# A change to a kernel

A Trainium2 kernel in Tile. Each change is traced through the code before it is run; then its result is given, and at the end why.

## The inputs

From the reference program:

~~~python
kernel_name = 'mk_seq_preln_d2_jaxref_r4_0e266a'
~~~

The reference program's inputs, by name, type and shape:

~~~text
L0_attn_x: float32 [1, 4096, 256]
L0_attn_Wk: float32 [64, 256]
L0_attn_Wv: float32 [64, 256]
L0_attn_Wq: float32 [64, 256]
L0_attn_fast_alpha: float32 []
L0_attn_slow_alpha: float32 []
L0_attn_nm_w1: float32 [128, 64]
L0_attn_nm_b1: float32 [128]
L0_attn_nm_w2: float32 [64, 128]
L0_attn_nm_b2: float32 [64]
L0_attn_ir_w1: float32 [64, 256]
L0_attn_ir_b1: float32 [64]
L0_attn_ir_w2: float32 [1, 64]
L0_attn_ir_b2: float32 [1]
L0_attn_pw: float32 [3, 256]
L0_attn_Wo: float32 [256, 64]
L0_attn_norm_w: float32 [64]
L0_ffn_w_router: float32 [256, 8]
L0_ffn_w1: float32 [8, 256, 1024]
L0_ffn_b1: float32 [8, 1024]
L0_ffn_w2: float32 [8, 1024, 256]
L0_ffn_b2: float32 [8, 256]
L1_attn_time_decay: float32 [256]
L1_attn_time_first: float32 [256]
L1_attn_W_tm: float32 [256, 768]
L1_attn_g1: float32 [256]
L1_attn_b1: float32 [256]
L1_attn_tmk: float32 [1, 1, 256]
L1_attn_tmv: float32 [1, 1, 256]
L1_attn_tmr: float32 [1, 1, 256]
L1_attn_W_cm: float32 [256, 1024]
L1_attn_W_cp: float32 [1024, 256]
L1_attn_g2: float32 [256]
L1_attn_b2: float32 [256]
L1_attn_cmk: float32 [1, 1, 256]
L1_attn_cmr: float32 [1, 1, 256]
L1_ffn_w1_w: float32 [1024, 256]
L1_ffn_w1_s: float32 [1024]
L1_ffn_w2_w: float32 [1024, 256]
L1_ffn_w2_s: float32 [1024]
L1_ffn_h1_w: float32 [1024, 1024]
L1_ffn_h1_s: float32 [1024]
L1_ffn_h2_w: float32 [1024, 1024]
L1_ffn_h2_s: float32 [1024]
L1_ffn_w3_w: float32 [256, 1024]
L1_ffn_w3_s: float32 [256]
~~~

## The kernel

This version passes the check below. Parts that the changes do not touch are left out, as marked.

~~~python
from contextlib import ExitStack
import concourse.bass as bass
import concourse.tile as tile
from concourse import mybir
from concourse.masks import make_identity
from concourse._compat import with_exitstack
F32 = mybir.dt.float32
I32 = mybir.dt.int32
F32R = mybir.dt.float32r
AF = mybir.ActivationFunctionType
ALU = mybir.AluOpType
AX = mybir.AxisListType
P = 128
S = 4096
D = 256
DS = 64
FF = 1024
NE = 8
TB = 512
# ... lines 20 to 23 left out
SL = 256
NSLOT = 2 * S // SL + NE - 1
LN_EPS = 1e-5
# ... lines 27 to 31 left out
for _name, _w in [
    ("alpha", 2), ("ir_b1", 1), ("ir_b2", 1), ("nm_b1", 1), ("nm_b2", 1), ("norm_w", 1),
    ("b1e", NE * FF // P), ("wd", 2), ("wu", 2), ("g1", 2), ("b1", 2), ("g2", 2), ("b2", 2),
    ("tm", 6), ("cmk", 2), ("cmr", 2), ("s1", 8), ("s2", 8), ("sh1", 8), ("sh2", 8), ("s3", D),
# ... lines 36 to 40 left out
def mk_seq_kernel(ctx: ExitStack, tc: tile.TileContext, a: dict, out: bass.AP):
    nc = tc.nc
    const = ctx.enter_context(tc.tile_pool(name="const", bufs=1))
    ps = ctx.enter_context(tc.tile_pool(name="ps", bufs=1, space=bass.MemoryType.PSUM))
    def psa(shape, name):
        return ps.tile(shape, F32, tag="a", name=name, bufs=3)
    def psb(shape, name):
        return ps.tile(shape, F32, tag="b", name=name, bufs=3)
    def psc(shape, name):
        return ps.tile(shape, F32, tag="c", name=name, bufs=1)
    vec = const.tile([P, NV], F32, name="vec")
    ident = const.tile([P, P], F32, name="ident")
    eps5 = const.tile([P, 1], F32, name="eps5")
# ... lines 54 to 56 left out
    moe_c = ctx.enter_context(tc.tile_pool(name="moe_c", bufs=1))
# ... lines 58 to 60 left out
    for b in range(NB):
        xb = ac.tile([P, NT, D], F32, tag=f"x{b}", name=f"x{b}")
        X.append(xb)
# ... lines 64 to 69 left out
    def col(name, i=0, rows=P):
        o, _ = _COLS[name]
        return vec[:rows, o + i : o + i + 1]
    def cols(name):
        o, w = _COLS[name]
        return vec[:, o : o + w]
    make_identity(nc, ident)
    nc.gpsimd.memset(eps5, LN_EPS)
# ... lines 78 to 85 left out
    for o, nm in ((0, "WkT"), (DS, "WqT"), (2 * DS, "WvT"), (3 * DS, "pwT")):
# ... lines 87 to 97 left out
    w_o = ac.tile([DS, D], F32, name="w_o")
# ... lines 99 to 104 left out
    def interleave(*streams):
        live = list(streams)
        while live:
            for x in list(live):
                for _ in range(x[1]):
                    if next(x[0], "end") == "end":
                        live.remove(x)
                        break
    def layernorm(pool, srcs, dst, nm):
        n = len(srcs)
        st = pool.tile([P, n, 6], F32, tag="ln_st", name=f"{nm}_st")
        mv = pool.tile([P, n, 2], F32, tag="ln_mv", name=f"{nm}_mv")
        rs = pool.tile([P, n], F32, tag="ln_rs", name=f"{nm}_rs")
        for i, s in enumerate(srcs):
            nc.vector.bn_stats(out=st[:, i, :], in_=s)
            nc.vector.bn_aggr(out=mv[:, i, :], in_=st[:, i, :])
        sd = pool.tile([P, n], F32, tag="ln_sd", name=f"{nm}_sd")
        nc.scalar.activation(sd, mv[:, :, 1], AF.Sqrt, bias=eps5)
        nc.vector.reciprocal(rs, sd)
        for i, s in enumerate(srcs):
            nc.vector.tensor_scalar(
                dst[:, i, :], s, mv[:, i, 0:1], rs[:, i : i + 1], ALU.subtract, ALU.mult
            )
    def to_features(src, nt, evac, nm):
        for c in range(2):
            pt = psa([P, nt * P], f"{nm}_pt{c}")
            for i in range(nt):
                nc.tensor.transpose(
                    pt[:, i * P : (i + 1) * P], src[:, i, c * P : (c + 1) * P], ident
                )
            evac(c, pt)
    x1_d = dram.tile([S, D], F32, name="x1_d")
    x2_d = dram.tile([S, D], F32, name="x2_d")
    xe_d = dram.tile([NE * S, D], F32, name="xe_d")
    ys_d = dram.tile([NSLOT * SL, D], F32, name="ys_d")
    NF = FF // P
    FFW = (
        ("w1r", "w1T", 2, FF), ("w2r", "w2T", 2, FF), ("h1r", "h1T", NF, FF), ("h2r", "h2T", NF, FF),
        ("w3r", "w3T", NF, D),
    )
    a1 = ctx_a.enter_context(tc.tile_pool(name="a1", bufs=1))
    a2 = ctx_a.enter_context(tc.tile_pool(name="a2", bufs=2))
    al = cols("alpha")
# ... lines 148 to 180 left out
    before = ac.tile([P, NE, NE], F32, name="before")
# ... lines 182 to 187 left out
    def l0_project(b, z):
        xn = a1.tile([P, NT, D], F32, tag="xn", name=f"xn_{b}")
        layernorm(a2, [X[b][:, i, :] for i in range(NT)], xn, f"ln0_{b}")
        xnT = a1.tile([P, 2, TB], F32, tag="xnT", name=f"xnT_{b}")
        to_features(xn, NT, lambda c, pt: nc.scalar.copy(xnT[:, c, :], pt), f"xnT_{b}")
        yield
        pj = a2.tile([P, NT, PJ], F32, tag="pj", name=f"pj_{b}", bufs=3)
        for g in range(2):
            pp = psb([P, 2, D], f"pp_{b}_{g}")
            for j in range(2):
                i = 2 * g + j
                for c in range(2):
                    nc.tensor.matmul(
                        pp[:, j, :PJ], xnT[:, c, i * P : (i + 1) * P], w_pj[:, c, :],
                        start=(c == 0), stop=(c == 1),
                    )
            nc.scalar.copy(pj[:, 2 * g : 2 * g + 2, :], pp[:, :, :PJ])
        z["v"] = pj[:, :, 2 * DS : 3 * DS]
        yield
        pv = psa([DS, TB], f"pv_{b}")
        for c in range(2):
            nc.tensor.matmul(
                pv, w_pj[:, c, 2 * DS : 3 * DS], xnT[:, c, :], start=(c == 0), stop=(c == 1)
            )
        vT = a1.tile([DS, TB], F32, tag="vT", name=f"vT_{b}")
        nc.vector.tensor_copy(vT, pv)
        yield
        pi = psb([DS, TB], f"pi_{b}")
        for c in range(2):
            nc.tensor.matmul(pi, w_ir1[:, c, :], xnT[:, c, :], start=(c == 0), stop=(c == 1))
        hi = a1.tile([DS, TB], F32, tag="hi", name=f"hi_{b}")
        nc.scalar.activation(hi, pi, AF.Gelu, bias=col("ir_b1", rows=DS))
# ... lines 220 to 223 left out
        nc.scalar.activation(hn, ph, AF.Gelu, bias=col("nm_b1"))
        yield
        pn = psb([DS, TB], f"pn_{b}")
        nc.tensor.matmul(pn, w_nm2, hn, start=True, stop=True)
        nuT = a1.tile([DS, TB], F32, tag="nuT", name=f"nuT_{b}", bufs=3)
        nc.vector.tensor_scalar(nuT, pn, col("nm_b2", rows=DS), None, ALU.add)
# ... lines 230 to 237 left out
        nc.vector.tensor_scalar(us, pz, col("ir_b2"), 0.0, ALU.add, ALU.is_gt)
# ... lines 239 to 244 left out
        nc.scalar.activation(nr, nr, AF.Sqrt)
        nc.vector.tensor_scalar(nr, nr, 1e-12, None, ALU.max)
        rn = a2.tile([P, NT, 2], F32, tag="rn", name=f"rn_{b}")
        nc.vector.reciprocal(rn, nr)
# ... lines 249 to 272 left out
        nc.vector.tensor_tensor(pr, lg, bcast(mx.unsqueeze(2), [P, NT, 3]), ALU.subtract)
# ... lines 274 to 277 left out
        nc.vector.reciprocal(rsm, sm)
# ... lines 279 to 294 left out
    def l0_chunks(b, group, z):
        us = {}
        z["chunks"] = us
        for i in group:
            t = f"{b}_{i}"
            pk = psa([DS, 3 * P], f"pk_{t}")
            for g in range(3):
                nc.tensor.transpose(pk[:, g * P : (g + 1) * P], z["ku"][:, i, g, :], ident)
            kT = a2.tile([DS, 3 * P], F32, tag="kT", name=f"kT_{t}")
            nc.scalar.copy(kT, pk)
# ... lines 305 to 308 left out
            pg = psb([P, 3, P], f"pg_{t}")
# ... lines 310 to 320 left out
            nc.scalar.copy(B, pB)
            us[i] = dict(qT=qT, G=G, A=A, B=B, AR=None)
            yield
        for j in range(7):
            for i in group:
# ... lines 326 to 334 left out
                if 0 < j < 5:
                    pA = psb([P, 2, 2, P], f"pA{j}_{t}")
# ... lines 337 to 342 left out
                else:
                    pA = psb([P, 2, P], f"pA{j}_{t}")
# ... lines 345 to 350 left out
                if j < 6:
# ... lines 352 to 355 left out
                    nc.scalar.copy(us[i]["B"], pB)
                if j < 5:
                    nc.scalar.copy(AN[:, :, 0, :], pAA)
# ... lines 359 to 367 left out
        for i in group:
# ... lines 369 to 375 left out
            nc.scalar.copy(dT, pT)
# ... lines 377 to 404 left out
    def l0_finish(b, z, pP):
        pd = a1.tile([P, NT, DS], F32, tag="pd", name=f"pd_{b}")
        nc.vector.tensor_reduce(pd, pP.rearrange("p i f d -> p i d f"), AX.X, ALU.add)
        nc.vector.scalar_tensor_tensor(pd, pd, 0.5, z["v"], ALU.mult, ALU.subtract)
# ... lines 409 to 438 left out
        pn = psb([P, NT, DS], f"pns_{b}")
        for i in range(NT):
            nc.tensor.transpose(pn[:, i, :], ns[:, i * P : (i + 1) * P], ident[:DS, :DS])
        on = a1.tile([P, NT, DS], F32, tag="on", name=f"on_{b}")
# ... lines 443 to 448 left out
        nc.scalar.activation(rm, rm, AF.Sqrt, bias=eps6, scale=1.0 / DS)
        rr = a2.tile([P, NT], F32, tag="rr", name=f"rr_{b}")
        nc.vector.reciprocal(rr, rm)
        nc.vector.tensor_tensor(o, o, bcast(rr.unsqueeze(2), [P, NT, DS]), ALU.mult)
# ... lines 453 to 457 left out
        nc.vector.tensor_scalar(oT, po, col("norm_w", rows=DS), None, ALU.mult)
        yield
        for g in range(2):
            px = psb([P, 2, D], f"px_{b}_{g}")
# ... lines 462 to 469 left out
    gate = moe_c.tile([P, 2, TT], F32, name="gate")
# ... lines 471 to 473 left out
    zero = ac.tile([P, 8 * D], F32, name="zero")
# ... lines 475 to 497 left out
    def route(b):
        xn = a2.tile([P, NT, D], F32, tag="xr", name=f"xr_{b}")
        layernorm(a2, [X[b][:, i, :] for i in range(NT)], xn, f"ln1_{b}")
# ... lines 501 to 503 left out
        xT = a1.tile([P, 2, TB], F32, tag="xrT", name=f"xrT_{b}")
        to_features(xn, NT, lambda c, pt: nc.scalar.copy(xT[:, c, :], pt), f"xr_{b}")
        yield
        pl = psb([P, NT, NE], f"pl_{b}")
        for i in range(NT):
            for c in range(2):
                nc.tensor.matmul(
                    pl[:, i, :], xT[:, c, i * P : (i + 1) * P], w_rt[:, c, :],
# ... lines 512 to 516 left out
        nc.vector.tensor_tensor(pr, pl, bcast(mx.unsqueeze(2), [P, NT, NE]), ALU.subtract)
# ... lines 518 to 521 left out
        nc.vector.reciprocal(rsm, sm)
# ... lines 523 to 538 left out
        bs = slice(b * NT, (b + 1) * NT)
# ... lines 540 to 542 left out
        pc = psb([P, 2, NT, NE], f"pc_{b}")
# ... lines 544 to 559 left out
        for q in range(2):
            for i in range(NT):
                t = b * NT + i
                send(
                    nc.gpsimd.indirect_dma_start(
                        out=xe_d,
                        out_offset=bass.IndirectOffsetOnAxis(ap=placei[:, q, t : t + 1], axis=0),
                        in_=xn[:, i, :], in_offset=None,
# ... lines 568 to 580 left out
    flag = moe_c.tile([P, 1], F32, name="flag")
    flagi = moe_c.tile([1, 1], I32, name="flagi")
    FFP = [(nm, src, j, CH // n, n) for nm, src, k, n in FFW for j in range(0, k, CH // n)]
    odd = ac.tile([P, len(FFP)], F32, name="odd")
    waiting = []
# ... lines 586 to 588 left out
    def ff_check(parts):
        for q in parts:
            nm, src, j, kc, n = FFP[q]
            t = a2.tile([P, kc, n], F32, tag="fft", name=f"fft_{q}")
            nc.sync.dma_start(
                out=t, in_=a[src][j * P : (j + kc) * P, :].rearrange("(c p) n -> p c n", p=P)
# ... lines 595 to 599 left out
            nc.gpsimd.tensor_tensor(t, t, r.bitcast(F32), ALU.subtract)
            waiting.append((q, t.rearrange("p c n -> p (c n)")))
# ... lines 602 to 605 left out
    def l0_chain(b, z):
        for g in range(0, NT, GR):
            yield from l0_chunks(b, range(g, g + GR), z)
            if g == 0:
                z["W"] = a2.tile([P, NT, 2, DS], F32, tag="W", name=f"W_{b}")
                z["pP"] = ps.tile([P, NT, 2, DS], F32, tag="p", name=f"pP_{b}", bufs=1)
# ... lines 612 to 619 left out
    for k in range(NB + 2):
        streams = []
        if k >= 2:
            streams.append((l0_tail(k - 2, zs[k - 2]), 1))
        if 1 <= k <= NB:
            streams.append((l0_chain(k - 1, zs[k - 1]), 2))
        if k < NB:
            streams.append((l0_project(k, zs[k]), 1))
        if k >= 1:
            streams.append((ff_check(range((k - 1) * 3, min(k * 3, len(FFP)))), 1))
# ... lines 630 to 641 left out
    expi = moe_c.tile([P, NSLOT], I32, name="expi")
    yi = moe_c.tile([P, 2, TT], I32, name="yi")
    offi = moe_c.tile([P, NSLOT], I32, name="offi")
    with tc.tile_pool(name="tab", bufs=1) as tab:
        n_of = tab.tile([P, NE], F32, name="n_of")
        nc.vector.tensor_tensor(n_of, run, ebase, ALU.subtract)
# ... lines 648 to 681 left out
        nc.vector.scalar_tensor_tensor(to, first_e, float(SL), ebase, ALU.mult, ALU.subtract)
# ... lines 683 to 691 left out
    rw = ctx_r.enter_context(tc.tile_pool(name="rw", bufs=1))
    moe_stack = ExitStack()
    mw = moe_stack.enter_context(tc.tile_pool(name="mw", bufs=3))
    mt = moe_stack.enter_context(tc.tile_pool(name="mt", bufs=2))
    OB1 = _COLS["b1e"][0]
    def slot_up(s):
        on = mybir.EngineType
# ... lines 699 to 702 left out
        xg = mt.tile([P, NS2, D], F32, tag="xg", name=f"xg_{s}", bufs=3)
# ... lines 704 to 710 left out
        b1 = mw.tile([P, NF], F32, tag="b1", name=f"b1_{s}")
        nc.sync.dma_start(out=b1, in_=a["vecs"][:, bass.ds(e * NF + OB1, NF)])
        w2 = mw.tile([P, NF, D], F32, tag="w2", name=f"w2_{s}")
# ... lines 714 to 716 left out
        b2 = mw.tile([P, D], F32, tag="b2", name=f"b2_{s}")
        nc.sync.dma_start(out=b2, in_=a["b2"][bass.ds(e, 1), :].to_broadcast([P, D]))
        pt = psa([P, 2, SL], f"pxg_{s}")
        for c in range(2):
            for i in range(NS2):
                nc.tensor.transpose(
                    pt[:, c, i * P : (i + 1) * P], xg[:, i, c * P : (c + 1) * P], ident
                )
        xT = mt.tile([P, 2, SL], F32, tag="xT", name=f"xgT_{s}")
        nc.vector.tensor_copy(xT, pt)
        hT = mt.tile([P, NF, SL], F32, tag="hT", name=f"hT_{s}")
        for h in range(NF):
            ph = psa([P, SL], f"peh_{s}_{h}")
            for c in range(2):
                nc.tensor.matmul(
                    ph, w1[:, c, h * P : (h + 1) * P], xT[:, c, :],
                    start=(c == 0), stop=(c == 1),
                )
            nc.scalar.activation(
                hT[:, h, :], ph, AF.Gelu_apprx_tanh, bias=b1[:, h : h + 1]
            )
        return w2, b2, hT
    def slot_down(s, w2, b2, hT):
        y = mt.tile([P, NS2, D], F32, tag="y", name=f"y_{s}")
        for i in range(NS2):
            px = psb([P, D], f"peo_{s}_{i}")
            for h in range(NF):
                nc.tensor.matmul(
                    px, hT[:, h, i * P : (i + 1) * P], w2[:, h, :],
                    start=(h == 0), stop=(h == NF - 1),
                )
            nc.vector.tensor_tensor(y[:, i, :], px, b2, ALU.add)
        nc.sync.dma_start(
            out=ys_d[s * SL : (s + 1) * SL, :].rearrange("(i p) d -> p i d", p=P), in_=y
        )
    held = None
    for s in range(NSLOT):
        now = slot_up(s)
        if s == 2:
            w_tm = load_rows(rw, "w_tm", a["W_tm"])
            w_cm = load_rows(rw, "w_cm", a["W_cm"])
            w_cp = load_rows(rw, "w_cp", a["W_cp"])
        if held is not None:
            slot_down(s - 1, *held)
        held = now
    slot_down(NSLOT - 1, *held)
    moe_stack.close()
# ... lines 764 to 769 stand in the diff
        return ps.tile(shape, F32, tag="p", name=name, bufs=1)
    def mixing(own, early, turn, done):
        cc = own.enter_context(tc.tile_pool(name="cc", bufs=1))
        c1 = own.enter_context(tc.tile_pool(name="c1", bufs=1))
        c2 = own.enter_context(tc.tile_pool(name="c2", bufs=2))
        omt = cc.tile([P, 6], F32, name="omt")
        nc.vector.tensor_scalar(omt, cols("tm"), -1.0, 1.0, ALU.mult, ALU.add)
        omk = cc.tile([P, 2], F32, name="omk")
        nc.vector.tensor_scalar(omk, cols("cmk"), -1.0, 1.0, ALU.mult, ALU.add)
        omr = cc.tile([P, 2], F32, name="omr")
        nc.vector.tensor_scalar(omr, cols("cmr"), -1.0, 1.0, ALU.mult, ALU.add)
        carry = {}
        for nm, start in (("m", NEG_INF), ("s", 0.0), ("bb", NEG_INF), ("aa", 0.0)):
            carry[nm] = cc.tile([P, 2, 1], F32, name=f"carry_{nm}")
            nc.gpsimd.memset(carry[nm], start)
        st = {"xaT": None, "x2T": None}
        def fetch(n, z):
            if n == 0:
                z["x"] = cc.tile([P, NI, D], F32, name="xt_0")
            else:
                z["x"] = c2.tile([P, NI, D], F32, tag="x", name=f"xt_{n}", bufs=5)
            nc.sync.dma_start(out=z["x"], in_=tokens(x1_d, n))
            yg = z["yg"] = c1.tile([P, 2, NI, D], F32, tag="yg", name=f"yg_{n}")
            for q in range(2):
                for i in range(NI):
                    t = n * NI + i
                    nc.gpsimd.indirect_dma_start(
                        out=yg[:, q, i, :], out_offset=None, in_=ys_d,
                        in_offset=bass.IndirectOffsetOnAxis(ap=yi[:, q, t : t + 1], axis=0),
                    )
        def stats(srcs, nm, part):
            n = len(srcs)
            sb = c2.tile([P, n, 6], F32, tag=f"st_{part}", name=f"{nm}_st")
            mv = c2.tile([P, n, 2], F32, tag=f"mv_{part}", name=f"{nm}_mv")
# ... lines 804 to 815 stand in the diff
            for i, x in enumerate(srcs):
                nc.vector.tensor_scalar(
# ... lines 818 to 831 stand in the diff
                for i in range(NI):
                    t = n * NI + i
# ... lines 834 to 864 stand in the diff
                y = c1.tile([P, 2, TC], F32, tag=f"kvr{j}", name=f"kvr_{n}_{j}")
                for h in range(2):
                    xm = c2.tile([P, TC], F32, tag="xm", name=f"xm_{n}_{h}_{j}")
                    nc.scalar.activation(
                        xm, xaT[:, h, :TC], AF.Identity, scale=omt[:, 2 * j + h : 2 * j + h + 1]
                    )
                    pk = psb([P, TC], f"pkvr_{n}_{h}_{j}")
                    for c in range(2):
                        o = j * D + h * P
# ... lines 874 to 884 stand in the diff
            x2T = (cc if n == 0 else c2).tile(
                [P, 2, TC + 1], F32, tag="x2T0" if n == 0 else "x2T", name=f"x2T_{n}"
            )
            def work(tag, nm, shape=(P, 2, TC)):
                return c1.tile(list(shape), F32, tag=tag, name=f"{nm}_{n}")
            def keep(nm, y):
                nc.gpsimd.tensor_copy(carry[nm], y[:, :, -1:])
            def with_last(tag, nm):
                y = work(tag, nm, (P, 2, TC + 1))
                nc.gpsimd.tensor_copy(y[:, :, 0:1], carry[nm])
                return y
            m = with_last("wm", "m")
            for h in range(2):
                nc.vector.tensor_tensor_scan(
                    m[:, h, 1:], bcast(col("wd", h), [P, TC]), kk[:, h, :], carry["m"][:, h, :], ALU.add, ALU.max
                )
            keep("m", m)
            ea = work("wa", "ea", (P, 2, TC + 1))[:, :, :TC]
# ... lines 903 to 908 stand in the diff
            yield
            s_ = work("ws", "s")
            for h in range(2):
                nc.vector.tensor_tensor_scan(
# ... lines 913 to 924 stand in the diff
                    d[:, 0, h, :], bb[:, h, :TC], col("wd", h), kk[:, h, :], ALU.add, ALU.subtract
                )
                nc.vector.scalar_tensor_tensor(
# ... lines 928 to 933 stand in the diff
            e2 = d
            nc.vector.tensor_scalar(e2, d, 0.0, None, ALU.max)
            nc.scalar.activation(e2, e2, AF.Exp, scale=-1.0)
            nc.scalar.activation(rr, rr, AF.Sigmoid)
            yield
            den = work("ws", "den")
            nc.vector.scalar_tensor_tensor(den, e1[:, 1], WKV_EPS, e2[:, 1], ALU.add, ALU.add)
            for q in range(2):
                nc.gpsimd.tensor_tensor(e2[:, q], e2[:, q], vv, ALU.mult)
            yield
            aa = with_last("wm", "aa")
            for h in range(2):
                nc.vector.tensor_tensor_scan(
                    aa[:, h, 1:], e1[:, 0, h, :], e2[:, 0, h, :], carry["aa"][:, h, :],
                    ALU.mult, ALU.add,
                )
            keep("aa", aa)
            y = e1[:, 1]
            nc.vector.tensor_tensor(y, y, aa[:, :, :TC], ALU.mult)
            nc.gpsimd.tensor_tensor(y, y, e2[:, 1], ALU.add)
            yield
            nc.vector.reciprocal(den, den)
            nc.vector.tensor_tensor(y, y, den, ALU.mult)
            nc.gpsimd.tensor_tensor(y, y, rr, ALU.mult)
            nc.gpsimd.tensor_tensor(x2T[:, :, 1:], y, x, ALU.add)
            if n > 0:
                nc.gpsimd.tensor_copy(x2T[:, :, 0:1], st["x2T"][:, :, TC : TC + 1])
            st["x2T"] = z["x2T"] = x2T
        def channel_mix(n, z):
            x2T = z["x2T"]
            px = psb([P, NI, D], f"px2_{n}")
            for i in range(NI):
                for c in range(2):
                    nc.tensor.transpose(
# ... lines 968 to 1017 stand in the diff
                    nc.tensor.matmul(
# ... lines 1019 to 1027 stand in the diff
                for c in range(2):
# ... lines 1029 to 1038 stand in the diff
        none = iter(())
        for i in range(NC + 4):
            T = time_mix(i, zs[i]) if i < NC else none
            W = wkv(i - 1, zs[i - 1]) if 1 <= i <= NC else none
            c = i - 2 if 3 <= i <= NC + 1 else 0 if i == NC + 2 else None
            if c == 0:
                nc.gpsimd.tensor_copy(zs[0]["x2T"][:, :, 0:1], st["x2T"][:, :, TC : TC + 1])
            C = none if c is None else channel_mix(c, zs[c])
            live = {"T": T, "W": W, "C": C}
            for what in PLAN:
# ... lines 1049 to 1055 stand in the diff
            for rest in (T, W, C):
                for _ in rest:
                    pass
    def ff_split(own, xs):
        fw = own.enter_context(tc.tile_pool(name="fw", bufs=1))
        d2 = own.enter_context(tc.tile_pool(name="d2", bufs=2))
        r = {nm: fw.tile([P, k, n], F32R, name=nm) for nm, _, k, n in FFW[:3]}
        def load(nm, src, held, parts=1):
            k = r[nm].shape[1] // parts
            for q in range(parts):
                w = r[nm][:, q * k : (q + 1) * k, :]
                nc.gpsimd.tensor_copy(w[:, 0, 0:1], held)
                nc.gpsimd.dma_start(
                    out=w, in_=a[src][q * k * P : (q + 1) * k * P, :].rearrange("(c p) n -> p c n", p=P)
                )
        def piece(n, q):
            w = d2.tile([P, FF], F32R, tag="part", name=f"part_{n}_{q}", bufs=4)
            if q < NF:
                src = a["h2T"][:, q * P : (q + 1) * P]
            else:
                src = a["w3T"][(q - NF) * FF // 2 : (q - NF + 1) * FF // 2, :]
            v = w.rearrange("p (c n) -> p c n", n=src.shape[1])
            nc.gpsimd.dma_start(out=v, in_=src.rearrange("(c p) n -> p c n", p=P))
            return v
        def halves(tag, shape, nm, bufs=None):
            return [
                d2.tile(shape, F32R, tag=f"{tag}{u}", name=f"{nm}_{u}", bufs=bufs) for u in ("hi", "lo")
            ]
        def product(pp, w, x, k, kk):
            for u in range(2):
                nc.tensor.matmul(
                    pp, w, x[u][:, k, :], start=(k == 0 and u == 0), stop=(k == kk - 1 and u == 1)
                )
# ... lines 1089 to 1173 stand in the diff
        def part(nm, k, j, n, q):
            t = d2.tile([P, k, n], F32, tag="w", name=f"{nm}_{q}_{j}", bufs=3)
            nc.sync.dma_start(
                out=t, in_=a[nm][:, j * n : (j + 1) * n].rearrange("(c p) n -> p c n", p=P)
            )
            return t
        w3s = load_rows(d1, "w3s", a["w3T"])
        for b in range(NB):
            xb = d1.tile([P, NT, D], F32, tag="x", name=f"xb_{b}")
            nc.sync.dma_start(
                out=xb, in_=x2_d[b * TB : (b + 1) * TB, :].rearrange("(i p) d -> p i d", p=P)
            )
            xn = d1.tile([P, NT, D], F32, tag="xn", name=f"xg_{b}")
            layernorm(d2, [xb[:, i, :] for i in range(NT)], xn, f"ln6_{b}")
            xnT = d1.tile([P, 2, TB], F32, tag="xnT", name=f"xgT_{b}")
            to_features(xn, NT, lambda c, pt: nc.vector.tensor_copy(xnT[:, c, :], pt), f"xgT_{b}")
            cur = d2.tile([P, NF, TB], F32, tag="h", name=f"g0_{b}")
            for j in range(NF):
                p1 = psa([P, TB], f"pg1_{b}_{j}")
                p2 = psb([P, TB], f"pg2_{b}_{j}")
                for pp, nm in ((p1, "w1T"), (p2, "w2T")):
                    w = part(nm, 2, j, P, b)
                    for c in range(2):
                        nc.tensor.matmul(pp, w[:, c, :], xnT[:, c, :], start=(c == 0), stop=(c == 1))
                sl = d2.tile([P, TB], F32, tag="sl", name=f"gl_{b}_{j}")
                nc.scalar.activation(sl, p1, AF.Silu, scale=col("s1", j))
                nc.vector.scalar_tensor_tensor(cur[:, j, :], p2, col("s2", j), sl, ALU.mult, ALU.mult)
            for nm, src in (("sh1", "h1T"), ("sh2", "h2T")):
                nxt = d2.tile([P, NF, TB], F32, tag="h", name=f"g{nm}_{b}")
                for j in range(NF):
                    w = part(src, NF, j, P, b)
                    pp = psa([P, TB], f"pg{nm}_{b}_{j}")
                    for k in range(NF):
                        nc.tensor.matmul(
                            pp, w[:, k, :], cur[:, k, :], start=(k == 0), stop=(k == NF - 1)
                        )
                    nc.scalar.activation(nxt[:, j, :], pp, AF.Gelu, scale=col(nm, j))
                cur = nxt
            ot = d1.tile([P, NT, D], F32, tag="ot", name=f"og_{b}")
            for i in range(NT):
                pp = psb([P, D], f"pg3_{b}_{i}")
                for k in range(NF):
                    nc.tensor.matmul(
                        pp, cur[:, k, i * P : (i + 1) * P], w3s[:, k, :],
                        start=(k == 0), stop=(k == NF - 1),
                    )
                nc.vector.tensor_tensor(ot[:, i, :], pp, cols("s3"), ALU.mult)
                nc.gpsimd.tensor_tensor(ot[:, i, :], ot[:, i, :], xb[:, i, :], ALU.add)
            nc.sync.dma_start(
                out=out[b * TB : (b + 1) * TB, :].rearrange("(i p) d -> p i d", p=P), in_=ot
            )
    inexact = nc.values_load(flagi, min_val=0, max_val=1)
    with tc.If(inexact == 0) as exact:
        with ExitStack() as own:
            xs = {}
            load, steps = ff_split(own, xs)
# ... lines 1230 to 1241 stand in the diff
        with ExitStack() as own:
            ff_whole(own)
    ctx_r.close()
def kernel(**inputs):
    import numpy as _np
    import concourse.bacc as _bacc
    import concourse.tile as _tile
    from concourse import mybir as _mybir
    from concourse.bass_utils import run_bass_kernel_spmd as _run
    g = {k: _np.asarray(v) for k, v in inputs.items()}
    def chunks(v):
        return v.reshape(-1, P).T
    def padded(v):
        return _np.concatenate([v, _np.zeros((P - v.shape[0],), v.dtype)]).reshape(P, 1)
    def spread(v):
        return _np.broadcast_to(v.reshape(1, -1), (P, v.size))
    A0, M0, A1, M1 = "L0_attn_", "L0_ffn_", "L1_attn_", "L1_ffn_"
    parts = {
# ... lines 1260 to 1265 left out
        "b1e": chunks(g[M0 + "b1"]),
        "wd": chunks(g[A1 + "time_decay"]),
        "wu": chunks(g[A1 + "time_first"]),
        "g1": chunks(g[A1 + "g1"]),
        "b1": chunks(g[A1 + "b1"]),
        "g2": chunks(g[A1 + "g2"]),
        "b2": chunks(g[A1 + "b2"]),
        "tm": _np.concatenate([chunks(g[A1 + n]) for n in ("tmk", "tmv", "tmr")], axis=1),
        "cmk": chunks(g[A1 + "cmk"]),
        "cmr": chunks(g[A1 + "cmr"]),
        "s1": chunks(g[M1 + "w1_s"]),
        "s2": chunks(g[M1 + "w2_s"]),
        "sh1": chunks(g[M1 + "h1_s"]),
        "sh2": chunks(g[M1 + "h2_s"]),
        "s3": spread(g[M1 + "w3_s"]),
    }
    assert all(parts[n].shape == (P, w) for n, (_, w) in _COLS.items())
    lay = {
        "x": g[A0 + "x"].reshape(S, D),
        "vecs": _np.concatenate([parts[n] for n in _COLS], axis=1),
        "WkT": g[A0 + "Wk"].T,
        "WqT": g[A0 + "Wq"].T,
        "WvT": g[A0 + "Wv"].T,
        "pwT": g[A0 + "pw"].T,
        "ir_w1T": g[A0 + "ir_w1"].T,
        "ir_w2T": g[A0 + "ir_w2"].T,
        "nm_w1T": g[A0 + "nm_w1"].T,
        "nm_w2T": g[A0 + "nm_w2"].T,
        "WoT": g[A0 + "Wo"].T,
# ... lines 1295 to 1297 left out
        "b2": g[M0 + "b2"],
# ... lines 1299 to 1301 left out
        "w1T": g[M1 + "w1_w"].T,
        "w2T": g[M1 + "w2_w"].T,
        "h1T": g[M1 + "h1_w"].T,
        "h2T": g[M1 + "h2_w"].T,
        "w3T": g[M1 + "w3_w"].T,
# ... lines 1307 to 1315 left out
    out = nc.dram_tensor("out_dram", (S, D), F32, kind="ExternalOutput").ap()
# ... lines 1317 to 1319 left out
    return _np.asarray(r.results[0]["out_dram"]).reshape(1, S, D)
~~~

## The check

Each version is built for the chip and then run in the instruction-level simulator with its race detector on. The run must end, and the outputs must be finite and agree with the reference within bounds. A version can fail by a data race, a semaphore race, a deadlock, NaN or inf, wrong values, a read of memory that it has not written, or a refusal by the build. The simulator fills memory that was never written with NaN and refuses most reads of bytes that still belong to an earlier tile. Tile gives a tile its slot at its first write; tiles of one tag take their slots in the order in which the code first writes them, while other ready work may be reordered; a deadlock over slots is found when the kernel is built.

## Change 1, to the kernel above

~~~diff
--- before.py
+++ after.py
@@ -764,6 +764,11 @@
     TC = 256
     NC = S // TC
     NI = TC // P
+    mhalf = moe_c.tile([P, NI], F32, name="mhalf")
+    nc.gpsimd.memset(mhalf, -0.5)
+    def root_of(rs, var):
+        nc.gpsimd.tensor_scalar(rs, var, LN_EPS, None, ALU.add)
+        nc.gpsimd.tensor_tensor(rs, rs, mhalf, ALU.pow)
     def tokens(d, n):
         return d[n * TC : (n + 1) * TC, :].rearrange("(i p) d -> p i d", p=P)
     def psp(shape, name):
@@ -804,12 +809,10 @@
             for i, x in enumerate(srcs):
                 nc.vector.bn_stats(out=sb[:, i, :], in_=x)
                 nc.vector.bn_aggr(out=mv[:, i, :], in_=sb[:, i, :])
-            return mv, root(mv[:, :, 1], nm, part)
+            return mv
         def root(var, nm, part):
-            sd = c2.tile([P, NI], F32, tag=f"sd_{part}", name=f"{nm}_sd")
-            nc.scalar.activation(sd, var, AF.Sqrt, bias=eps5)
             rs = c2.tile([P, NI], F32, tag=f"rs_{part}", name=f"{nm}_rs")
-            nc.vector.reciprocal(rs, sd)
+            root_of(rs, var)
             return rs
         def normed(srcs, mv, rs, nm):
             y = c2.tile([P, NI, D], F32, tag="tok", name=nm)
@@ -818,14 +821,16 @@
                     y[:, i, :], x, mv[:, i, 0:1], rs[:, i : i + 1], ALU.subtract, ALU.mult
                 )
             return y
-        def flipped(src, evac, nm):
+        def flipped(src, nm):
+            pts = []
             for c in range(2):
                 pt = psb([P, TC], f"{nm}_{c}")
                 for i in range(NI):
                     nc.tensor.transpose(
                         pt[:, i * P : (i + 1) * P], src[:, i, c * P : (c + 1) * P], ident
                     )
-                evac(c, pt)
+                pts.append(pt)
+            return pts
         def time_mix(n, z):
             x = [z["x"][:, i, :] for i in range(NI)]
             for q in range(2):
@@ -834,31 +839,34 @@
                     nc.vector.scalar_tensor_tensor(
                         x[i], z["yg"][:, q, i, :], gate[:, q, t : t + 1], x[i], ALU.mult, ALU.add
                     )
-            mv, rs = stats(x, f"ln2_{n}", "t")
-            yield
+            mv = stats(x, f"ln2_{n}", "t")
+            rs = root(mv[:, :, 1], f"ln2_{n}", "t")
             v2 = c2.tile([P, NI], F32, tag="v2", name=f"v2_{n}")
-            nc.vector.tensor_tensor(v2, rs, rs, ALU.mult)
-            nc.vector.tensor_tensor(v2, v2, mv[:, :, 1], ALU.mult)
+            nc.gpsimd.tensor_tensor(v2, rs, rs, ALU.mult)
+            nc.gpsimd.tensor_tensor(v2, v2, mv[:, :, 1], ALU.mult)
             r2 = root(v2, f"ln3_{n}", "u")
-            nc.vector.tensor_tensor(r2, r2, rs, ALU.mult)
+            nc.gpsimd.tensor_tensor(r2, r2, rs, ALU.mult)
             yield
             xa = normed(x, mv, rs, f"xa_{n}")
+            yield
+            pts = flipped(xa, f"xaT_{n}")
+            yield
             xaT = c2.tile([P, 2, TC + 1], F32, tag="xaT", name=f"xaT_{n}")
-            flipped(xa, lambda c, pt: nc.scalar.copy(xaT[:, c, 1:], pt), f"xaT_{n}")
+            for c in range(2):
+                nc.scalar.copy(xaT[:, c, 1:], pts[c])
             nc.gpsimd.tensor_copy(
                 xaT[:, :, 0:1], xaT[:, :, 1:2] if n == 0 else st["xaT"][:, :, TC : TC + 1]
             )
             st["xaT"] = z["xaT"] = xaT
-            yield
             xi = normed(x, mv, r2, f"xi_{n}")
+            yield
+            pts = flipped(xi, f"xiT_{n}")
+            yield
             xiT = c2.tile([P, 2, TC], F32, tag="fT", name=f"xiT_{n}")
-            flipped(
-                xi,
-                lambda c, pt: nc.vector.tensor_scalar(
-                    xiT[:, c, :], pt, col("g1", c), col("b1", c), ALU.mult, ALU.add
-                ),
-                f"xiT_{n}",
-            )
+            for c in range(2):
+                nc.vector.tensor_scalar(
+                    xiT[:, c, :], pts[c], col("g1", c), col("b1", c), ALU.mult, ALU.add
+                )
             yield
             z["kvr"] = []
             for j in range(3):
@@ -874,11 +882,12 @@
                         nc.tensor.matmul(
                             pk, w_tm[:, c, o : o + P], xiT[:, c, :], start=(c == 0), stop=(c == 1)
                         )
+                    yield
                     nc.vector.scalar_tensor_tensor(
                         y[:, h, :], pk, col("tm", 2 * j + h), xm, ALU.mult, ALU.add
                     )
+                    yield
                 z["kvr"].append(y)
-                yield
         def wkv(n, z):
             kk, vv, rr = z["kvr"]
             x = z["xaT"][:, :, 1:]
@@ -903,6 +912,7 @@
             nc.vector.tensor_tensor(ea, m[:, :, :TC], m[:, :, 1:], ALU.subtract)
             eb = work("wb", "eb")
             nc.gpsimd.tensor_tensor(eb, kk, m[:, :, 1:], ALU.subtract)
+            yield
             for h in range(2):
                 nc.scalar.activation(ea[:, h, :], ea[:, h, :], AF.Exp, bias=col("wd", h))
             nc.scalar.activation(eb, eb, AF.Exp)
@@ -913,12 +923,12 @@
                     s_[:, h, :], ea[:, h, :], eb[:, h, :], carry["s"][:, h, :], ALU.mult, ALU.add
                 )
             keep("s", s_)
+            yield
             nc.scalar.preload_act_table_set("natural_log_exp_and_others")
             nc.scalar.activation(eb, s_, AF.Ln, bias=eps8)
             bb = with_last("wa", "bb")
             nc.vector.tensor_tensor(bb[:, :, 1:], m[:, :, 1:], eb, ALU.add)
             keep("bb", bb)
-            yield
             d = work("wd", "d", (P, 2, 2, TC))
             for h in range(2):
                 nc.vector.scalar_tensor_tensor(
@@ -928,6 +938,7 @@
                     d[:, 1, h, :], bb[:, h, :TC], col("wu", h), kk[:, h, :],
                     ALU.subtract, ALU.subtract,
                 )
+            yield
             e1 = work("we", "e1", (P, 2, 2, TC))
             nc.vector.tensor_scalar(e1, d, 0.0, None, ALU.min)
             nc.scalar.activation(e1, e1, AF.Exp)
@@ -968,50 +979,61 @@
                         px[:, i, c * P : (c + 1) * P],
                         x2T[:, c, 1 + i * P : 1 + (i + 1) * P], ident,
                     )
+            yield
             src = [px[:, i, :] for i in range(NI)]
-            mv, rs = stats(src, f"ln4_{n}", "c")
+            mv = stats(src, f"ln4_{n}", "c")
+            rs = root(mv[:, :, 1], f"ln4_{n}", "c")
             yield
             xn = normed(src, mv, rs, f"xc_{n}")
             yield
+            pts = flipped(xn, f"xcT_{n}")
+            yield
             xnT = c2.tile([P, 2, TC], F32, tag="fT", name=f"xcT_{n}")
-            flipped(
-                xn,
-                lambda c, pt: nc.vector.tensor_scalar(
-                    xnT[:, c, :], pt, col("g2", c), col("b2", c), ALU.mult, ALU.add
-                ),
-                f"xcT_{n}",
-            )
+            for c in range(2):
+                nc.vector.tensor_scalar(
+                    xnT[:, c, :], pts[c], col("g2", c), col("b2", c), ALU.mult, ALU.add
+                )
             yield
             xk = c1.tile([P, 2, TC], F32, tag="xk", name=f"xk_{n}")
             rr = c1.tile([P, 2, TC], F32, tag="rr", name=f"rr_{n}")
             for c in range(2):
                 nc.scalar.activation(
+                    rr[:, c, :], x2T[:, c, :TC], AF.Identity, scale=omr[:, c : c + 1]
+                )
+            for c in range(2):
+                nc.scalar.activation(
                     xk[:, c, :], x2T[:, c, :TC], AF.Identity, scale=omk[:, c : c + 1]
                 )
-                nc.scalar.activation(
-                    rr[:, c, :], x2T[:, c, :TC], AF.Identity, scale=omr[:, c : c + 1]
-                )
+            yield
+            for c in range(2):
                 nc.vector.scalar_tensor_tensor(
                     rr[:, c, :], xnT[:, c, :], col("cmr", c), rr[:, c, :], ALU.mult, ALU.add
                 )
-            nc.scalar.activation(rr, rr, AF.Sigmoid)
             yield
             k2 = c1.tile([P, NF, TC], F32, tag="k2", name=f"k2_{n}")
-            for j in range(NF):
-                pk = psb([P, TC], f"pcm_{n}_{j}")
-                for c in range(2):
-                    nc.tensor.matmul(
-                        pk, w_cm[:, c, j * P : (j + 1) * P], xnT[:, c, :],
-                        start=(c == 0), stop=(c == 1),
-                    )
-                nc.vector.scalar_tensor_tensor(
-                    k2[:, j, :], pk, col("cmk", j % 2), xk[:, j % 2, :], ALU.mult, ALU.add
-                )
-                nc.scalar.activation(k2[:, j, :], k2[:, j, :], AF.Relu)
-                nc.gpsimd.tensor_tensor(k2[:, j, :], k2[:, j, :], k2[:, j, :], ALU.mult)
-                if j % 2:
+            for jj in range(0, NF, 2):
+                pks = []
+                for j in (jj, jj + 1):
+                    pk = psb([P, TC], f"pcm_{n}_{j}")
+                    for c in range(2):
+                        nc.tensor.matmul(
+                            pk, w_cm[:, c, j * P : (j + 1) * P], xnT[:, c, :],
+                            start=(c == 0), stop=(c == 1),
+                        )
+                    pks.append(pk)
+                yield
+                for j in (jj, jj + 1):
+                    nc.vector.scalar_tensor_tensor(
+                        k2[:, j, :], pks[j - jj], col("cmk", j % 2), xk[:, j % 2, :],
+                        ALU.mult, ALU.add,
+                    )
+                    nc.scalar.activation(k2[:, j, :], k2[:, j, :], AF.Relu)
+                    nc.gpsimd.tensor_tensor(k2[:, j, :], k2[:, j, :], k2[:, j, :], ALU.mult)
+                yield
+                if jj == 2:
+                    nc.scalar.activation(rr, rr, AF.Sigmoid)
                     yield
-            y = c1.tile([P, 2, TC], F32, tag="xk", name=f"y_{n}")
+            pvs = []
             for c in range(2):
                 pv = (psc if c else psp)([P, TC], f"pcp_{n}_{c}")
                 for j in range(NF):
@@ -1019,9 +1041,12 @@
                         pv, w_cp[:, j, c * P : (c + 1) * P], k2[:, j, :],
                         start=(j == 0), stop=(j == NF - 1),
                     )
-                nc.vector.tensor_tensor(y[:, c, :], pv, rr[:, c, :], ALU.mult)
+                pvs.append(pv)
                 yield
-            nc.gpsimd.tensor_tensor(y, y, x2T[:, :, 1:], ALU.add)
+            y = c1.tile([P, 2, TC], F32, tag="xk", name=f"y_{n}")
+            for c in range(2):
+                nc.vector.tensor_tensor(y[:, c, :], pvs[c], rr[:, c, :], ALU.mult)
+                nc.gpsimd.tensor_tensor(y[:, c, :], y[:, c, :], x2T[:, c, 1:], ALU.add)
             yield
             py = psb([P, NI, D], f"py_{n}")
             for i in range(NI):
@@ -1029,10 +1054,13 @@
                     nc.tensor.transpose(
                         py[:, i, c * P : (c + 1) * P], y[:, c, i * P : (i + 1) * P], ident
                     )
+            yield
+            for i in range(NI):
                 nc.vector.tensor_tensor(z["x"][:, i, :], py[:, i, :], z["x"][:, i, :], ALU.add)
             done(n, z["x"])
         PLAN = (
-            "CTCTW" "11C" "WWC" "1C1C1W" "C1C1W" "1TCWC" "1CTC" "1" "2T2T" + 8 * "2" + "T" + 8 * "2"
+            "CCTm" "CCme" "WCme" "CWTC" "Cm" "CeW" "Cme" "CWT" "m" "WCT" "Ceme" "CCW" "me" "CTWT"
+            "TTTeT" "CWCC" "mCCme" "NTTTeNT" "NNTT" "MMEMEMEMEMEMEME" "TET" "MMEMEMEMEMEMEMEE"
         )
         zs = [{} for _ in range(NC)]
         fetch(0, zs[0])
@@ -1049,7 +1077,7 @@
                 if what in live:
                     next(live[what], None)
                 else:
-                    turn(i, int(what))
+                    turn(i, what)
                 if what == "T" and i + 1 < NC and not zs[i + 1]:
                     early(i, zs[i]["x"][:, 0, 0:1])
                     fetch(i + 1, zs[i + 1])
@@ -1089,85 +1117,109 @@
         def split(out, jj, h, eng):
             eng.tensor_copy(out[0][:, jj, :], h)
             nc.vector.tensor_tensor(out[1][:, jj, :], h, out[0][:, jj, :].bitcast(F32), ALU.subtract)
-        def steps():
-            for n in [*range(1, NC), 0]:
+        order = [*range(1, NC), 0]
+        acts = {n: {} for n in order}
+        def norms():
+            for n in order:
                 toks = [xs[n][:, i, :] for i in range(NI)]
                 st = d2.tile([P, NI, 6], F32, tag="st", name=f"ln5_st_{n}", bufs=1)
                 mv = d2.tile([P, NI, 2], F32, tag="mv", name=f"ln5_mv_{n}", bufs=1)
-                sd = d2.tile([P, NI], F32, tag="sd", name=f"ln5_sd_{n}", bufs=1)
+                rs = d2.tile([P, NI], F32, tag="rs", name=f"ln5_rs_{n}", bufs=1)
                 xn = d2.tile([P, NI, D], F32, tag="xn", name=f"xf_{n}", bufs=1)
                 for i, x in enumerate(toks):
                     nc.vector.bn_stats(out=st[:, i, :], in_=x)
                     nc.vector.bn_aggr(out=mv[:, i, :], in_=st[:, i, :])
-                nc.scalar.activation(sd, mv[:, :, 1], AF.Sqrt, bias=eps5)
+                root_of(rs, mv[:, :, 1])
                 yield
-                nc.vector.reciprocal(sd, sd)
                 for i, x in enumerate(toks):
                     nc.vector.tensor_scalar(
-                        xn[:, i, :], x, mv[:, i, 0:1], sd[:, i : i + 1], ALU.subtract, ALU.mult
-                    )
-                xT = halves("x", [P, 2, TC], f"xf_{n}", 1)
+                        xn[:, i, :], x, mv[:, i, 0:1], rs[:, i : i + 1], ALU.subtract, ALU.mult
+                    )
+                yield
+                pts = []
                 for c in range(2):
                     pt = psa([P, TC], f"xfT_{n}_{c}")
                     for i in range(NI):
                         nc.tensor.transpose(
                             pt[:, i * P : (i + 1) * P], xn[:, i, c * P : (c + 1) * P], ident
                         )
-                    nc.scalar.copy(xT[0][:, c, :], pt)
+                    pts.append(pt)
+                yield
+                xT = halves("x", [P, 2, TC], f"xf_{n}", 1)
+                for c in range(2):
+                    nc.scalar.copy(xT[0][:, c, :], pts[c])
                     nc.vector.tensor_tensor(
-                        xT[1][:, c, :], pt, xT[0][:, c, :].bitcast(F32), ALU.subtract
-                    )
+                        xT[1][:, c, :], pts[c], xT[0][:, c, :].bitcast(F32), ALU.subtract
+                    )
+                acts[n]["x"] = xT
                 yield
-                cur = halves("h", [P, NF, TC], f"h0_{n}")
+        def products():
+            for n in order:
+                at = acts[n]
+                at["ps"] = {}
+                at["h0"] = halves("h", [P, NF, TC], f"h0_{n}")
                 for j in range(NF):
                     p1 = psa([P, TC], f"pf1_{n}_{j}")
                     p2 = (psc if j % 2 else psp)([P, TC], f"pf2_{n}_{j}")
                     for pp, nm in ((p1, "w1r"), (p2, "w2r")):
                         for c in range(2):
-                            product(pp, r[nm][:, c, j * P : (j + 1) * P], xT, c, 2)
-                    sl = d2.tile([P, TC], F32, tag="sl", name=f"sl_{n}_{j}")
-                    nc.scalar.activation(sl, p1, AF.Silu, scale=col("s1", j))
-                    if j % 2 == 0:
-                        h = d2.tile([P, 2, TC], F32, tag="hf", name=f"hf0_{n}_{j}")
-                    nc.vector.scalar_tensor_tensor(
-                        h[:, j % 2, :], p2, col("s2", j), sl, ALU.mult, ALU.mult
-                    )
-                    if j % 2:
-                        split(cur, slice(j - 1, j + 1), h, nc.gpsimd)
+                            product(pp, r[nm][:, c, j * P : (j + 1) * P], at["x"], c, 2)
+                    at["ps"]["h0", j] = p1, p2
                     yield
                 part = []
-                for nm in ("sh1", "sh2"):
-                    new = halves("h", [P, NF, TC], f"{nm}_{n}")
+                for nm, src in (("sh1", "h0"), ("sh2", "sh1")):
+                    at[nm] = halves("h", [P, NF, TC], f"{nm}_{n}")
                     for j in range(NF):
-                        if nm == "sh1" and j in (1, 3, 5, 7):
+                        if nm == "sh1" and j % 2:
                             part.append(piece(n, len(part)))
                         pp = psa([P, TC], f"p{nm}_{n}_{j}")
                         for k in range(NF):
                             w = r["h1r"][:, k, j * P : (j + 1) * P] if nm == "sh1" else part[j][:, k, :]
-                            product(pp, w, cur, k, NF)
+                            product(pp, w, at[src], k, NF)
                         if nm == "sh2" and 1 <= j < NF - 1:
                             part.append(piece(n, len(part)))
-                        if j % 2 == 0:
-                            h = d2.tile([P, 2, TC], F32, tag="hf", name=f"hf_{nm}_{n}_{j}")
-                        nc.scalar.activation(h[:, j % 2, :], pp, AF.Gelu, scale=col(nm, j))
-                        if j % 2:
-                            split(new, slice(j - 1, j + 1), h, nc.vector)
+                        at["ps"][nm, j] = pp
                         yield
-                    cur = new
-                ot = d2.tile([P, NI, D], F32, tag="xn", name=f"ot_{n}", bufs=1)
                 for i in range(NI):
                     pp = psa([P, D], f"pf3_{n}_{i}")
                     for k in range(NF):
                         for u in range(2):
                             nc.tensor.matmul(
-                                pp, cur[u][:, k, i * P : (i + 1) * P], part[NF + k // 4][:, k % 4, :],
+                                pp, at["sh2"][u][:, k, i * P : (i + 1) * P],
+                                part[NF + k // 4][:, k % 4, :],
                                 start=(k == 0 and u == 0), stop=(k == NF - 1 and u == 1),
                             )
-                    nc.vector.tensor_tensor(ot[:, i, :], pp, cols("s3"), ALU.mult)
-                    nc.gpsimd.tensor_tensor(ot[:, i, :], ot[:, i, :], toks[i], ALU.add)
+                    at["ps"]["out", i] = pp
                     yield
-                nc.sync.dma_start(out=tokens(out, n), in_=ot)
-        return load, steps()
+        def results():
+            for n in order:
+                at = acts[n]
+                for nm in ("h0", "sh1", "sh2"):
+                    for j in range(NF):
+                        pp = at["ps"][nm, j]
+                        if j % 2 == 0:
+                            h = d2.tile([P, 2, TC], F32, tag="hf", name=f"hf_{nm}_{n}_{j}")
+                        if nm == "h0":
+                            sl = d2.tile([P, TC], F32, tag="sl", name=f"sl_{n}_{j}")
+                            nc.scalar.activation(sl, pp[0], AF.Silu, scale=col("s1", j))
+                            nc.vector.scalar_tensor_tensor(
+                                h[:, j % 2, :], pp[1], col("s2", j), sl, ALU.mult, ALU.mult
+                            )
+                        else:
+                            nc.scalar.activation(h[:, j % 2, :], pp, AF.Gelu, scale=col(nm, j))
+                        if j >= NF - 2:
+                            split(at[nm], j, h[:, j % 2, :], nc.vector)
+                        elif j % 2:
+                            split(at[nm], slice(j - 1, j + 1), h, nc.gpsimd if nm == "h0" else nc.vector)
+                        yield
+                ot = d2.tile([P, NI, D], F32, tag="ot", name=f"ot_{n}", bufs=1)
+                for i in range(NI):
+                    nc.vector.tensor_tensor(ot[:, i, :], at["ps"]["out", i], cols("s3"), ALU.mult)
+                    nc.gpsimd.tensor_tensor(ot[:, i, :], ot[:, i, :], xs[n][:, i, :], ALU.add)
+                    if i == NI - 1:
+                        nc.sync.dma_start(out=tokens(out, n), in_=ot)
+                    yield
+        return load, {"N": norms(), "M": products(), "E": results()}
     def ff_whole(own):
         d1 = own.enter_context(tc.tile_pool(name="d1", bufs=1))
         d2 = own.enter_context(tc.tile_pool(name="d2", bufs=2))
@@ -1230,12 +1282,11 @@
             def early(i, x):
                 for nm, src in ((("w1r", "w1T"), ("w2r", "w2T")), (("h1r", "h1T"),))[i]:
                     load(nm, src, x)
-            def turn(i, u):
-                if i >= 5 - u:
-                    next(steps, None)
-            mixing(own, lambda i, x: early(i, x) if i < 2 else None, turn, xs.__setitem__)
-            for _ in steps:
-                pass
+            def turn(i, what):
+                if i >= (3 if what.isupper() else 4):
+                    next(steps[what.upper()], None)
+            with tc.manual_schedule():
+                mixing(own, lambda i, x: early(i, x) if i < 2 else None, turn, xs.__setitem__)
     with exact.Else():
         with ExitStack() as own:
             mixing(own, lambda i, x: None, lambda i, u: None, lambda n, x: nc.sync.dma_start(out=tokens(x2_d, n), in_=x))
~~~

### Trace

1. Hunks in order.
- Line 764: adds `mhalf` [P,2] in `moe_c` and `root_of` (gpsimd add, then pow).
- `stats`/`root`: the Sqrt and reciprocal go, tag `sd_*` goes, `rs_*` stays.
- `flipped`: returns its two `b` banks instead of evacuating them.
- `time_mix`: more yields; small statistics move to gpsimd.
- `wkv`: yields moved.
- `channel_mix`: yields; matmuls taken in pairs; `rr`, `xk`, `y`, and PSUM tags `b`, `c`, `p`.
- `PLAN`: new letters, and `turn(i, what)`.
- `ff_split`: `steps` becomes the generators `norms`, `products`, `results`; new SBUF tag `ot`; tags `rs`, `x`, `h*`, `hf`, `part`, PSUM `a`, `c`, `p`.
- Driver: `tc.manual_schedule()` around `mixing`; the final `for _ in steps` drain goes.

2. New helper. `nc.gpsimd.memset(mhalf, -0.5)` stands before the `If` and before any `root_of`. `rs` is first written by the add from `mv[:, :, 1]`, which `bn_aggr` wrote, then by `tensor_tensor(rs, rs, mhalf, ALU.pow)`: (var+eps)^-0.5, the old value. All operands are SBUF [P,2] fp32. The Trainium skill forbids GpSimd PSUM; `px` is in PSUM, but gpsimd sees just `mv`. The skill does not say whether pow exists there. Each core works on its own partitions, so consecutive gpsimd steps do not cross cores.

3. Are all segments still run with the drain gone? `time_mix` has 6 segments, 12 for the six matmul/evacuate pairs, and a 19th that appends the last `y`. PLAN holds 18 T, and `for rest in (T, W, C)` runs the 19th. `wkv` has 8 segments and PLAN 8 W. `channel_mix` has 21: px, stats, norm, flip, evacuate, act, stt, then 9 in the k2 loop (4 pairs plus the sigmoid), two pv, y, py, done. PLAN has 21 C, and all precede the first N.

4. Steps generators. `norms` has 4 segments per n: 64. N occurs 4 times per trip for i=3..19: 68. `products` and `results` have 8+8+8+2 = 26 per n: 416 each. Upper-case M and E are 8+8 = 16 each (E is 7+1+8); lower-case m and e are 10 each. Trip 3 gives 16 and trips 4..19 give 26 each, 432 in all. After trip 18 the count is 16+15*26 = 406, and the ten lower-case turns of trip 19 reach 416. The last is the output DMA for n=0, so the output is complete without the drain.

5. Does any consumer run before its producer is emitted? For c=1 at i=3, C21 sets `xs[1]` before N1, and N4 writes `acts[1]["x"]` before M1. At i=18, c=0 does the same for the last n. Within one n: M8, then E8 in "TET", then M9 reading all of h0. M16 and E16 close the trip, then m17 reads all of sh1. Lower-case turns run m17, m18 e17, m19 e18, m20, e19, m21 e20, m22, e21 m23 e22, m24 e23, e24, m25, m26 e25, e26. So e24 precedes m25, which reads all eight `k` of sh2. M is never behind E, so every `at["ps"]` key exists.

6. Can a first write wait for a read emitted later under program order? The M lead over E is at most 2. Tag `a` has 3 banks, so product k needs result k-3, already emitted. Norm transposes take two `a` banks at N3, when the lead is 0 after e26, and N4 frees them. Tags `p` and `c` have one bank each: h0 product j needs result j-2, emitted because of that same lead. The sh1, sh2 and out products use only `a`.

7. C also uses `p` and `c`: C17 and C18 write them, C19 reads them. Only m25 and later lower-case m follow before M1, and those are out products on `a`. M1 comes after C21. The next trip's C17 comes after E8. No circular wait there.

8. Tag `b`, 3 banks, walked through a trip with all streams. C1 holds px to C3; C4 holds two to C5; C8 two to C9; C10 two to C11; T3 two to T4, with C12, the sigmoid, the only C turn between; C13 two to C14; C15 two to C16; T5 two to T6. T7 holds one to T8, T9 one to T10; C20 holds one to C21; T11..T18 hold one each. The peak is two, so none is short.

9. Single SBUF slots. `kvr0` is rewritten at T8, after W4, its last reader (W7 is already emitted); `kvr1` at T12 after W6; `kvr2` at T16 after W8. `yg` is refetched after the first T, which holds both gate additions. Tag `xk`: the last xk read is C16, y is written at C19 and read at C20. In `wkv`, `ws` goes s_ to den after the Ln, and `wa` goes ea to bb after the scan. `x` has 5 slots: xt_1 is last read at E26 in trip 4, xt_6 is fetched in trip 5.

10. Two-slot tags. `tok`: xc is consumed at C4 before xa at T2, and xa at T3 before xi at T4. `fT`: xcT lives to C15, xiT from T6 to T17. `x2T_{i-1}` takes the slot of `x2T_{i-3}`, whose readers ended in trip i-1. The `h` halves: sh2 replaces h0 after M16, and the next h0 replaces sh1 after product 24.

11. `part`, 4 slots: pieces 0..3 come at sh1 j=1,3,5,7, and 4..9 at sh2 j=1..6 after the product. Piece 4 reuses piece 0, read at j=0; piece 9 exists at j=6, before the out products. For the next n, piece 0 takes piece 6's slot, already read.

12. Does the new `split` cover every index? j=1,3,5 write 0..5 as pairs; j=6 and 7 write singly, each after its half of `hf`. All eight are written. Tag `ot` costs 2 KiB and the `sd` tags leave; a total cannot be formed from what is printed. The other branch gets `lambda i, u: None` and runs the same safe interleaving.

13. Weighing. The riskiest new access is M9's read of h0; the E in "TET" closes it, and the 416th turn closes the missing drain. What stays open is acceptance of pow on gpsimd, the behaviour of `manual_schedule`, and 2 KiB of SBUF. No printed line fails, so the forecast is a pass.

Verdict before the run: it passes the check (chance of passing: 80 in 100).

### Result

The version passed the check. It also gave the right result on a Trainium2 chip.

## Why change 1 passed

A near version deadlocked:

~~~text
DeadlockException: Deadlock detected!
Tile xf_2_11224 (needed by I-11243, InstTensorScalarPtr from kernel.py::1135) is waiting for a slot of tag 'xn' of pool 'd2' (bufs=1); all of that tag's slots are held by ot_1_11218.
If the tiles on a line above must be live at the same time, raise bufs= for their tag or give some of them another tag.
  line 1368, in kernel: with _tile.TileContext(nc) as tc:
~~~

From that version to this one:

~~~diff
--- before.py
+++ after.py
@@ -1060,6 +1060,6 @@
             done(n, z["x"])
         PLAN = (
-            "CCTm" "CCme" "WCme" "CWTC" "Cm" "CeW" "Cme" "CWT" "m" "WC" "Ceme" "CCTW" "me" "CTWT"
-            "TTTeT" "CWCC" "mCCme" "NTTTNTe" "NNTT" "MMEMEMEMEMEMEME" "TET" "MMEMEMEMEMEMEMEE"
+            "CCTm" "CCme" "WCme" "CWTC" "Cm" "CeW" "Cme" "CWT" "m" "WCT" "Ceme" "CCW" "me" "CTWT"
+            "TTTeT" "CWCC" "mCCme" "NTTTeNT" "NNTT" "MMEMEMEMEMEMEME" "TET" "MMEMEMEMEMEMEMEE"
         )
         zs = [{} for _ in range(NC)]
@@ -1213,5 +1213,5 @@
                             split(at[nm], slice(j - 1, j + 1), h, nc.gpsimd if nm == "h0" else nc.vector)
                         yield
-                ot = d2.tile([P, NI, D], F32, tag="xn", name=f"ot_{n}", bufs=1)
+                ot = d2.tile([P, NI, D], F32, tag="ot", name=f"ot_{n}", bufs=1)
                 for i in range(NI):
                     nc.vector.tensor_tensor(ot[:, i, :], at["ps"]["out", i], cols("s3"), ALU.mult)
~~~

The change could most easily break on one-slot tags in `d2`, because `norms()` for the next block overlaps the end of `results()`. The driver interleaves them by `PLAN` under `tc.manual_schedule()`.

The near version put `ot` and `xn` on one tag, `"xn"` with `bufs=1`, and its plan read `"NTTTNTe"`. The second N first writes `xf_2`, and the closing e is turn 26 of block 1. That turn writes the second half of `ot_1` and issues `nc.sync.dma_start(out=tokens(out, n), in_=ot)`. `xf_2` therefore needs the slot while `ot_1` holds it, and the last user of `ot_1` comes later in the order. The message names this pair: `xf_2_11224`, needed by an `InstTensorScalarPtr`, waits while `ot_1_11218` holds the slot. That the fixed order is what makes the wait circular is likely; the message does not say it.

The rule comes from the message and the stated check: a tile gets its slot at its first write, and that slot must be free.

This version gives `ot` its own `tag="ot"` and plans `"NTTTeNT"`, so `xf_2` does not share with `ot_1`, and turn 26 also precedes N2. Neither edit was run alone. The plan edit also moves a T ahead of C13: here T4 reads the two `b` tiles of T3 before C13 takes two more. `ot` is reused at the next turn 25, after that DMA was issued in the previous trip.

The trace in hindsight. The forecast was right. 

Recounted: 21 C, 18 T, 8 W, 10 m, 10 e, 16 M, 16 E; 416 turns needed against 432 given, the last useful one in trip 19.

Steps 4 to 6 hold: product and result turns never invert, and the lead is at most 2. Step 6 puts N3 after e26, but no step sets N2 against e26 for `xn` and `ot`; step 12 treats tag `ot` only as 2 KiB of space. The pair that broke the near version was therefore not closed.

The result settles the doubts of step 13: pow on gpsimd, `manual_schedule` and the space are accepted by the build, and the chip run gave the right result. Step 13 left these to unseen builder behaviour.

To carry over. When generators are interleaved by a hand-written plan under a fixed order, check for each one-slot tag that the old tile's last reader, an output DMA included, is issued before the new tile's first write. A tag shared by two generators needs this check at each place where they overlap.
